# Two-word packed sort records, with decoding after the sort, and a re-sequenced ScalarE dense loop

A Trainium2 kernel in raw Bass, reviewed for correctness before it was run.

## The reference

~~~python
import numpy as np
import jax
import jax.numpy as jnp
def _softmax(x, axis=-1):
    return jax.nn.softmax(x, axis=axis)
def _gelu(x):
    return jax.nn.gelu(x, approximate=True)
def _silu(x):
    return jax.nn.silu(x)
def _sigmoid(x):
    return jax.nn.sigmoid(x)
def _layernorm(x, axis=-1, eps=1e-05):
    m = jnp.mean(x, axis=axis, keepdims=True)
    v = jnp.var(x, axis=axis, keepdims=True)
    return (x - m) / jnp.sqrt(v + eps)
def _scatter_add(tgt, idx, src, axis=0):
    return tgt.at[idx].add(src)
def _segment_sum(src, seg, n):
    return jax.ops.segment_sum(src, seg, n)
kernel_name = 'mk_gnn_resnorm_d2_gnn_r64_35e775'
def setup_inputs(seed: int=0):
    np.random.seed(seed)
    _w = jnp.asarray
    def _rec_inputs():
        import jax
        import jax.numpy as jnp
        _gk = jax.random.key(seed)
        x = -0.0002117 + 1 * jax.random.normal(jax.random.fold_in(_gk, 1), (100000, 256), jnp.float32)
        src = jax.random.randint(jax.random.fold_in(_gk, 2), (25000,), 0, 100000, jnp.int32)
        dst = jax.random.randint(jax.random.fold_in(_gk, 3), (25000,), 0, 100000, jnp.int32)
        _o = jnp.argsort(dst, stable=True)
        src = src[_o]
        dst = dst[_o]
        return (x, src, dst)
    x, src, dst = _rec_inputs()
    def _L0_gnn_setup():
        import jax, jax.numpy as jnp
        import numpy as np
        N_NODES = 100000
        N_EDGES = 25000
        D_IN = 256
        D_OUT = 256
        key = jax.random.key(seed)
        k1, k2, k3, k4 = jax.random.split(key, 4)
        x = jax.random.normal(k1, (N_NODES, D_IN), dtype=jnp.float32)
        edge_index = jax.random.randint(k2, (2, N_EDGES), 0, N_NODES, dtype=jnp.int64)
        W = jax.random.normal(k3, (D_OUT, D_IN), dtype=jnp.float32) * (1.0 / np.sqrt(D_IN))
        b = jax.random.normal(k4, (D_OUT,), dtype=jnp.float32) * 0.01
        return {'x': x, 'edge_index': edge_index, 'W': W, 'b': b}
    _L0_gnn_all = _L0_gnn_setup()
    _L0_gnn_in = {k: v for k, v in _L0_gnn_all.items() if k in ('W', 'b')}
    del _L0_gnn_all
    def _L1_gnn_setup():
        import jax, jax.numpy as jnp
        import numpy as np
        N = 100000
        E = 50000
        FIN = 256
        FOUT = 256
        K = 4
        key = jax.random.key(seed)
        k1, k2, k3 = jax.random.split(key, 3)
        x = jax.random.normal(k1, (N, FIN), dtype=jnp.float32)
        edge_index = jax.random.randint(k2, (2, E), 0, N, dtype=jnp.int32)
        stdv = 1.0 / np.sqrt(FIN * K)
        weights = jax.random.uniform(k3, (K, FIN, FOUT), dtype=jnp.float32, minval=-stdv, maxval=stdv)
        return {'x': x, 'edge_index': edge_index, 'weights': weights}
    _L1_gnn_all = _L1_gnn_setup()
    _L1_gnn_in = {k: v for k, v in _L1_gnn_all.items() if k in ('weights',)}
    del _L1_gnn_all
    return {'x': x, 'src': src, 'dst': dst, 'L0_gnn_W': _L0_gnn_in['W'], 'L0_gnn_b': _L0_gnn_in['b'], 'L1_gnn_weights': _L1_gnn_in['weights']}
def reference(x, src, dst, L0_gnn_W, L0_gnn_b, L1_gnn_weights):
    import jax
    import jax.numpy as jnp
    def _L0_gnn_ref(x, edge_index, W, b):
        import jax, jax.numpy as jnp
        import numpy as np
        N_NODES = 100000
        N_EDGES = 25000
        D_IN = 256
        D_OUT = 256
        h = jnp.einsum('nd,od->no', x, W) + b
        row, col = (edge_index[0], edge_index[1])
        msgs = h[col]
        out = jax.ops.segment_sum(msgs, row, num_segments=h.shape[0])
        return out
    def _L1_gnn_ref(x, edge_index, weights):
        import jax, jax.numpy as jnp
        import numpy as np
        N = 100000
        E = 50000
        FIN = 256
        FOUT = 256
        K = 4
        src, dst = (edge_index[0], edge_index[1])
        def spmm(z):
            out = jnp.zeros_like(z).at[dst].add(z[src])
            return out.at[src].add(z[dst])
        zs = [x]
        for _ in range(1, weights.shape[0]):
            x = spmm(x)
            zs.append(x)
        return jnp.einsum('knf,kfo->no', jnp.stack(zs), weights)
    edge_index = jnp.stack([src, dst])
    x = _layernorm(x + _L0_gnn_ref(x, edge_index, L0_gnn_W, L0_gnn_b), axis=-1)
    x = _layernorm(x + _L1_gnn_ref(x, edge_index, L1_gnn_weights), axis=-1)
    return x
_drawn_inputs = setup_inputs
def setup_inputs(seed=0):
    import zlib
    import numpy as np
    out = dict(_drawn_inputs(seed))
    spreads = {}
    factors = {'L0_gnn_b': 8.0}
    for name, (base, spread) in spreads.items():
        noise = np.random.default_rng([zlib.crc32(name.encode()), seed]).standard_normal(out[name].shape)
        drawn = base * np.exp(spread * noise) if base else spread * noise
        out[name] = jnp.asarray(drawn.astype(out[name].dtype))
    for name, factor in factors.items():
        out[name] = (out[name] * factor).astype(out[name].dtype)
    return out
~~~

## The kernel before

This version passed the check below.

Parts that the change does not touch are left out, as marked.

~~~python
from contextlib import ExitStack
import concourse.bass as bass
from concourse import mybir
ALU = mybir.AluOpType
ACT = mybir.ActivationFunctionType
F32 = mybir.dt.float32
I32 = mybir.dt.int32
P = 128
EPS = 1e-5
def gnn_kernel(nc, x, src, dst, w0, b0, w1, out):
    N, D = x.shape
    E = src.shape[0]
    K = w1.shape[0]
    C = D // P
    G = 8
    NT = -(-(2 * E) // (P * G)) * G
    NB = NT // G
    A = 4
    PT = NT // A
    FREE = A * P
    LOGF = FREE.bit_length() - 1
    NSORT = P * FREE
    LOGN = NSORT.bit_length() - 1
    FLAG = float(1 << 17)
    PAD = float((1 << 17) - 1)
    SKIP = float(1 << 18)
    EP = 125
    EF = E // EP
    DR = 4 * P
    ND = -(-N // DR)
    DU = 2
    assert D == 256 and K == 4 and EP * EF == E and NT % (A * 1) == 0 and PT <= P
    assert 2 * E <= NT * P <= NSORT and N < PAD and ND == 2 * NB * DU and 2 * EF <= FREE
    with ExitStack() as ctx:
        def sb(name, shape, dt=F32):
            return ctx.enter_context(nc.sbuf_tensor(name, shape, dt))
        def psum(name):
            return ctx.enter_context(nc.psum_tensor(name, [P, 512], F32))
        def sem(name):
            return ctx.enter_context(nc.semaphore(name))
        def dram(name, shape):
            return nc.dram_tensor(name, shape, F32, kind="Internal").ap()
        keys_dram = dram("keys_dram", [P + NSORT + P])
        first_dram = dram("first_dram", [A, PT])
        x1t_dram = dram("x1t_dram", [NB, P, G * D])
        rows_dram = {k: dram(f"r{k}_dram", [NT * P, D]) for k in (3, 2, 1)}
        edge_dram = dram("edge_dram", [NT, 2, D])
        start_dram = nc.dram_tensor("start_dram", [NSORT, 1], I32, kind="Internal").ap()
        ident = sb("ident", [P, P])
        ones = sb("ones", [P, 1])
        eps = sb("eps", [P, 1])
        bias_bc = sb("bias_bc", [P, D])
        w0_in = sb("w0_in", [P, C, D])
        w0t = sb("w0t", [P, C, D])
        wk = sb("wk", [P, K, C, D])
        edge_i = sb("edge_i", [P, 2, FREE], I32)
        sort_a = sb("sort_a", [P, 3, FREE])
        sort_b = sb("sort_b", [P, 3, FREE])
        place_i = sb("place_i", [P, FREE], I32)
        place = sb("place", [P, FREE])
        swap = sb("swap", [P, FREE // 2], I32)
        signs = sb("signs", [P, LOGN - LOGF])
        sign_row = sb("sign_row", [P, LOGN - LOGF, P])
        kbefore = sb("kbefore", [P, FREE])
        kprev = kbefore[:, 0:FREE:P]
        kafter = sb("kafter", [P, A])
        flag_x = sb("flag_x", [P, FREE])
        partner_x = sb("partner_x", [P, FREE])
        begin_x = sb("begin_x", [P, FREE])
        whole_x = sb("whole_x", [P, FREE])
        start_x = sb("start_x", [P, FREE])
        own_id_x = sb("own_id_x", [P, FREE])
        zeros = sb("zeros", [P, FREE])
        carry_a = sb("carry_a", [P, P])
        carry_b = sb("carry_b", [P, P + 1])
        dest_x = sb("dest_x", [P, FREE])
        kcol = sb("kcol", [P, NT])
        flagcol = sb("flagcol", [P, NT])
        wholecol = sb("wholecol", [P, NT])
        index = sb("index", [P, NT + G, 7], I32)
        index_now = sb("index_now", [P, 2, G, 3], I32)
        count = sb("count", [P, NT])
        first_bc = sb("first_bc", [P, A, PT])
        seam_eq = sb("seam_eq", [P, A, A, PT])
# ... lines 85 to 89 left out
        seam_rstd = sb("seam_rstd", [P, A])
        start_now = sb("start_now", [P, 2, G], I32)
        seam_dest = sb("seam_dest", [P, 2, A], I32)
        seam_node = sb("seam_node", [P, A], I32)
        got = sb("got", [P, G, D])
        own = sb("own", [P, G, D])
# ... lines 96 to 133 left out
        signs_copied = sem("signs_copied")
        sort_v = sem("sort_v")
        sort_turned = sem("sort_turned")
        sort_copied = sem("sort_copied")
        keys_out = sem("keys_out")
        keys_back = sem("keys_back")
        first_out = sem("first_out")
        first_back = sem("first_back")
        facts_v = sem("facts_v")
        place_set = sem("place_set")
        table_set = sem("table_set")
        carry_v = sem("carry_v")
        carry_turned = sem("carry_turned")
        facts_done = sem("facts_done")
        facts_turned = sem("facts_turned")
        index_done = sem("index_done")
        seam_facts = sem("seam_facts")
        seam_mask = sem("seam_mask")
        starts_kept = sem("starts_kept")
        idx_ready = sem("idx_ready")
# ... lines 154 to 209 left out
        class Steps:
            def __init__(self, eng, s, base=0):
                self.eng, self.s, self.base, self.n = eng, s, base, 0
            def did(self, ins):
                ins.then_inc(self.s, 1)
                self.n += 1
            def settle(self):
                self.eng.wait_ge(self.s, self.base + self.n)
        def col(t, a, j):
            return t[:, bass.ds(a + j, 1)]
        block = ctx.enter_context(nc.Block())
        def network():
            for k in range(1, LOGN + 1):
                if k < LOGN:
                    yield "flip", k
                if k > LOGF:
                    yield "turn", 0
                    for j in range(k - 1, LOGF - 1, -1):
                        yield "step", 1 << (j - LOGF)
                    yield "turn", 0
                for j in range(min(k, LOGF) - 1, -1, -1):
                    yield "step", 1 << j
                if k < LOGN:
                    yield "flip", k
        STEP_V, FLIP_V = 7, 1
        moves = sum(kind != "flip" for kind, _ in network())
        sort_out = (sort_a, sort_b)[moves % 2]
        SORT_V = sum({"step": STEP_V, "flip": FLIP_V, "turn": 0}[kind] for kind, _ in network()) + 5
        SORT_V0 = 5
        def dense_base(m, u):
            g = m * DU + u
            if isinstance(g, int):
                return max(N - (ND - g) * DR, 0)
            return g * DR + (N - ND * DR)
        def dense_rows(t, m, u):
            return t[bass.ds(dense_base(m, u), DR), :].rearrange("(p g) d -> p (g d)", g=4)
        @block.sync
        def _(sp):
            HP = G // 2
            for h, (node, part) in enumerate(((src, dst), (dst, src))):
                for c, v in enumerate((node, part)):
                    sp.dma_start(edge_i[0:EP, c, h * EF:(h + 1) * EF],
                                 v.rearrange("(p f) -> p f", f=EF)).then_inc(edges_in, 16)
            sp.dma_start(w0_in[:, :, :], w0.rearrange("(c p) d -> p c d", p=P)).then_inc(weights_in, 16)
            sp.dma_start(wk[:, :, :, :], w1.rearrange("k (c p) o -> p k c o", p=P)).then_inc(weights_in, 16)
            sp.dma_start(bias_bc[:, :], b0.partition_broadcast(P)).then_inc(weights_in, 16)
            sp.wait_ge(guard_set, 1)
            sp.dma_start(keys_dram[0:P].rearrange("(a f) -> a f", a=1), kbefore[0:1, 0:P]).then_inc(keys_out, 16)
            sp.dma_start(keys_dram[P + NSORT:].rearrange("(a f) -> a f", a=1), kbefore[0:1, 0:P]).then_inc(keys_out, 16)
            sp.wait_ge(place_set, 1)
            sp.dma_start(start_dram.rearrange("(p f) a -> p (f a)", p=P), place_i[:, :]).then_inc(table_set, 16)
            sp.wait_ge(sort_v, SORT_V)
            sp.dma_start(keys_dram[P:P + NSORT].rearrange("(p f) -> p f", f=FREE),
                         sort_out[:, 0, :]).then_inc(keys_out, 16)
            sp.dma_start(first_dram.rearrange("a p -> p a"), sort_out[0:PT, 0, 0:FREE:P],
                         allow_slow_non_contiguous=True).then_inc(first_out, 16)
            sp.wait_ge(keys_out, 48)
            sp.dma_start(kbefore[:, :], keys_dram[P - 1:P - 1 + NSORT].rearrange("(p f) -> p f", f=FREE)).then_inc(keys_back, 16)
            sp.dma_start(kafter[:, :], keys_dram[2 * P:2 * P + NSORT]
                         .rearrange("(p a f) -> p a f", a=A, f=P)[:, :, 0], allow_slow_non_contiguous=True).then_inc(keys_back, 16)
            sp.wait_ge(first_out, 16)
            sp.dma_start(first_bc[:, :, :], first_dram.partition_broadcast(P)).then_inc(first_back, 16)
            def keys(gb, i):
                if not (isinstance(gb, int) and gb == 0):
                    sp.wait_ge(eq_done, G * gb)
                sp.dma_start(key_bc[:, :, :],
                             keys_dram[bass.ds(P + i * (G * P), G * P)].partition_broadcast(P)
                             ).then_inc(key_in, 16)
            def pair_rows(t, i, q):
                return t[bass.ds(i * (G * P) + 2 * q * P, 2 * P), :].rearrange("(t s) d -> s t d", s=P)
            def pair_x1t(i, q):
                return x1t_dram[bass.ds(i, 1), :, 2 * q * D:(2 * q + 2) * D].rearrange("a p f -> (a p) f")
            def store_x1t(i, q):
                sp.wait_ge(x1t_copied, HP * i + q + 1)
                sp.dma_start(pair_x1t(i, q), x1t[:, 2 * q:2 * q + 2, :]).then_inc(x1t_out[q], 16)
            def load_x1t(s, i, q):
                gb = s * NB + i
                if isinstance(gb, int) and gb == NB:
                    sp.wait_ge(x1_done, HP * NB)
                else:
                    sp.wait_ge(got_used, G * (gb - 1) + 2 * q + 2)
                sp.dma_start(own[:, 2 * q:2 * q + 2, :], pair_x1t(i, q)).then_inc(x1t_in[q], 16)
# ... lines 292 to 360 left out
            for s in (1, 2, 3):
# ... lines 362 to 364 left out
                if s < 3:
# ... lines 366 to 368 left out
                    last_rows, first_rows = ev[:, :, P - 1, :], ev[:, :, 0, :]
                else:
                    sp.wait_ge(edge_out, 32 * NB)
                    ev = edge_dram.rearrange("(p a) h d -> p a h d", a=A)
# ... lines 373 to 378 left out
            for j in range(G):
                sp.wait_ge(scattered[j], 16 * NB)
            sp.wait_ge(sm_out, 16 * A * 4)
        @block.gpsimd
        def _(gp):
            gp.memset(ident[:, :], 0.0).then_inc(const_set, 1)
            gp.memset(ones[:, :], 1.0).then_inc(const_set, 1)
            gp.memset(eps[:, :], EPS).then_inc(const_set, 1)
            gp.iota(place_i[:, :], pattern=[[1, FREE]], base=0, channel_multiplier=FREE).then_inc(place_set, 1)
            gp.wait_ge(const_set, 3)
            gp.affine_select(out=ident[:, :], in_=ident[:, :], compare_op=ALU.not_equal, fill=1.0,
                             base=0, pattern=[[-1, P]], channel_multiplier=1).then_inc(const_set, 1)
            gp.wait_ge(seam_facts, 1)
            for a in range(A):
                gp.affine_select(out=seam_eq[0:PT, a, :, :], in_=seam_eq[0:PT, a, :, :], compare_op=ALU.is_gt,
                                 fill=0.0, base=-a, pattern=[[1, A], [A, PT]],
                                 channel_multiplier=-A).then_inc(seam_mask, 1)
            gp.wait_ge(index_done, 1)
            HP = G // 2
            row_bound = {"x": gp.to_reg(N - 1), "slot": gp.to_reg(NT * P - 1), "place": gp.to_reg(NSORT - 1)}
            def take(i, b, fields, nth):
                lo, hi = fields
                gp.tensor_copy(index_now[:, b, :, 0:hi - lo], index[:, bass.ds(G * i, G), lo:hi]).then_inc(idx_ready, 1)
                gp.wait_ge(idx_ready, nth)
                gp.sem_inc(passed_g, 1)
            def gather(dst, table, b, j, f, bound, s):
                gp.indirect_dma_start(dst, None, table, bass.IndirectOffsetOnAxis(index_now[:, b, j, f:f + 1], 0),
                                      bounds_check=row_bound[bound], oob_is_err=False).then_inc(s, 16)
            def seam_scatter(s):
                gp.wait_ge(sm_res, s + 1)
                if s < 3:
                    for q in range(HP):
                        gp.wait_ge(r_out[q], 16 * NB * (s + 1))
                table, h, bound = (out, 1, "x") if s == 3 else (rows_dram[3 - s], 0, "slot")
                for a in range(A):
                    gp.indirect_dma_start(table[:, :], bass.IndirectOffsetOnAxis(seam_dest[0:PT, h, a:a + 1], 0),
                                          seam_res[0:PT, a, :], None, bounds_check=row_bound[bound], oob_is_err=False
                                          ).then_inc(sm_out, 16)
                gp.wait_ge(sm_out, 16 * A * (s + 1))
            def tabulate(i, b, fresh):
# ... lines 419 to 421 left out
                for j in range(G):
                    gp.indirect_dma_start(start_dram[:, :], bass.IndirectOffsetOnAxis(index_now[:, b, j, 0:1], 0),
                                          index_now[:, b, j, 1:2], None, bounds_check=row_bound["place"], oob_is_err=False
                                          ).then_inc(table_out[b], 16)
            gp.wait_ge(table_set, 16)
# ... lines 427 to 474 left out
            def later_stage(s, i, b, wait_half, last=False, do_gather=True, do_scatter=False):
# ... lines 476 to 484 left out
                for j in range(G):
# ... lines 486 to 489 left out
                    if do_scatter:
                        gp.wait_ge(y_done, HP * (i - 1) + j // 2 + 1)
                        gp.sem_inc(passed_g, 1)
                        gp.indirect_dma_start(out[:, :], bass.IndirectOffsetOnAxis(index_now[:, b, j, 1:2], 0),
                                              x1[:, j, :], None, bounds_check=row_bound["x"], oob_is_err=False
                                              ).then_inc(scattered[j], 16)
            for s in (1, 2, 3):
# ... lines 497 to 510 left out
        def _(pe):
# ... lines 512 to 515 left out
                    mm = pe.transpose(bank[0][:, (c * C + o) * P:(c * C + o + 1) * P],
                                      w0_in[:, o, c * P:(c + 1) * P], ident[:, :])
            mm.then_inc(w0_turned, 1)
            pe.wait_ge(signs_set, 1)
            for n in range(LOGN - LOGF):
                mm = pe.transpose(bank[1 + n // 4][:, (n % 4) * P:(n % 4 + 1) * P], sign_row[:, n, :], ident[:, :])
            mm.then_inc(signs_turned, 1)
            pe.wait_ge(w0_copied, 1)
            pe.wait_ge(signs_copied, 2)
            nv, buf, other = SORT_V0, sort_a, sort_b
            for kind, _ in network():
                if kind == "turn":
                    pe.wait_ge(sort_v, nv)
                    for h in range(3):
                        for a in range(A):
                            mm = pe.transpose(bank[h][:, a * P:(a + 1) * P], buf[:, h, a * P:(a + 1) * P], ident[:, :])
                    mm.then_inc(sort_turned, 1)
                nv += {"step": STEP_V, "flip": FLIP_V, "turn": 0}[kind]
                if kind != "flip":
                    buf, other = other, buf
            pe.wait_ge(carry_v, 1)
            pe.transpose(bank[0][:, 0:P], carry_a[:, :], ident[:, :]).then_inc(carry_turned, 1)
            pe.wait_ge(carry_v, 2)
            pe.transpose(bank[1][:, 0:P], carry_b[:, 0:P], ident[:, :]).then_inc(carry_turned, 1)
            pe.wait_ge(facts_done, 1)
            for n, t in enumerate((sort_out[:, 0, :], flag_x, whole_x, partner_x, dest_x, sort_out[:, 1, :], own_id_x, start_x)):
                for a in range(A):
                    mm = pe.transpose(bank[n][:, a * P:(a + 1) * P], t[:, a * P:(a + 1) * P], ident[:, :])
            mm.then_inc(facts_turned, 1)
            pe.wait_ge(index_done, 1)
            HP = G // 2
            def dense_bank(alone, n):
                return bank[(5, 6, 7, 4 if alone else 5)[n]]
            def dense_turn(m, n, alone=False, first=False):
                u, v = n // 2, n % 2
                if v == 0:
                    pe.wait_ge(dx1_done, DU * m + u + 1)
                if n == 3 and not alone:
                    pe.wait_ge(dadded, 4 * m + 1)
                elif not first:
                    pe.wait_ge(dadded, 4 * (m - 1) + (4 if n == 0 and not alone else n + 1))
                for g in (2 * v, 2 * v + 1):
                    for c in range(C):
# ... lines 559 to 704 left out
                seam(s)
        @block.scalar
        def _(act):
            HP = G // 2
            act.wait_ge(w0_turned, 1)
            act.copy(w0t[:, :, :].rearrange("p c d -> p (c d)"), bank[0][:, :]).then_inc(w0_copied, 1)
            act.wait_ge(signs_turned, 1)
            act.copy(signs[:, 0:4], bank[1][:, 0:4 * P:P]).then_inc(signs_copied, 1)
            act.copy(signs[:, 4:LOGN - LOGF], bank[2][:, 0:(LOGN - LOGF - 4) * P:P]).then_inc(signs_copied, 1)
            nv, nturn, ncopy, buf, other = SORT_V0, 0, 0, sort_a, sort_b
            for kind, _ in network():
                if kind == "turn":
                    nturn += 1
                    act.wait_ge(sort_turned, nturn)
                    for h in range(3):
                        act.copy(other[:, h, :], bank[h][:, :]).then_inc(sort_copied, 1)
                    ncopy += 3
                elif kind == "step":
                    act.wait_ge(sort_v, nv)
                    act.wait_ge(sort_copied, ncopy)
                    act.copy(other[:, 1:3, :], buf[:, 1:3, :]).then_inc(sort_copied, 1)
                    ncopy += 1
                nv += {"step": STEP_V, "flip": FLIP_V, "turn": 0}[kind]
                if kind != "flip":
                    buf, other = other, buf
            def copy_pair(dst, q, w):
                act.copy(dst[:, 2 * q:2 * q + 2, :].rearrange("p g d -> p (g d)"), bank[q][:, :]).then_inc(w, 1)
            def first_stage(i, first=False, last=False):
                for q in range(HP):
                    act.wait_ge(got_used, G * i + 2 * q + 2)
# ... lines 735 to 737 left out
                    v = bank[q][:, :].rearrange("p (g c f) -> p c g f", g=2, c=C)
                    act.copy(firsts_t[:, :, bass.ds(G * i + 2 * q, 2)], v[:, :, :, 0]).then_inc(agg_copied, 1)
                    act.copy(lasts_t[:, :, bass.ds(G * i + 2 * q, 2)], v[:, :, :, P - 1]).then_inc(agg_copied, 1)
                act.wait_ge(cnt_done, i + 1)
                act.copy(count[:, bass.ds(G * i, G)], bank[4][:, 0:G]).then_inc(cnt_copied, 1)
                m = i + NB
                dense_copy(m, 0)
                dense_copy(m, 1)
                for q in range(HP):
                    if q == 0:
                        dense_apply(m - 1, 1, 1)
                    elif q == 1:
                        dense_apply(m, 0, 1)
                    elif q == 2:
                        dense_copy(m, 2)
                    act.wait_ge(var_done, HP * i + q + 1)
                    act.activation(rstd[:, 2 * q:2 * q + 2], mv[:, 2 * q:2 * q + 2, 1], ACT.Sqrt, bias=eps[:, :]).then_inc(std_done, 1)
# ... lines 755 to 788 left out
            def dense_root(m, h, u):
                act.wait_ge(dvar[h], DU * m + u + 1)
                act.activation(drstd[:, u, h, :], dmv[:, u, h, :, 1], ACT.Sqrt, bias=eps[:, :]).then_inc(dstd[h], 1)
            def dense_apply(m, h, u):
                act.wait_ge(dscale[h], DU * m + u + 1)
                if h == 0 and not (isinstance(m, int) and m == 0):
                    act.wait_ge(dadded, 4 * (m - 1) + 2 * u + 2)
                t, t_out, done = ((dx, dx1, dx1_done), (dy, dy, dy_done))[h]
# ... lines 797 to 799 left out
                ins.then_inc(done, 1)
            def dense_copy(m, n, alone=False):
                u, v = n // 2, n % 2
                act.wait_ge(dturned, 4 * m + n + 1)
                act.copy(dx1t[:, u, 2 * v:2 * v + 2, :].rearrange("p g d -> p (g d)"),
                         bank[(5, 6, 7, 4 if alone else 5)[n]][:, :]).then_inc(dx1t_copied, 1)
            def seam_first_stage():
                act.wait_ge(sm_rows, 1)
                for c in range(C):
                    act.copy(seam_last[0:PT, :, c * P:(c + 1) * P],
                             bank[c][0:PT, :].rearrange("p (a f) -> p a f", a=A)).then_inc(sm_rows_c, 1)
                v = bank[5][0:PT, :].rearrange("p (a f) -> p a f", a=A)
                act.copy(seam_cnt[0:PT, 0, :], v[:, :, 0]).then_inc(sm_rows_c, 1)
                act.copy(seam_cnt[0:PT, 1, :], v[:, :, P - 1]).then_inc(sm_rows_c, 1)
                seam_root(0)
                act.wait_ge(sm_turned, 1)
                for h in range(2):
                    act.copy(seam_x1t[:, 2 * h:2 * h + 2, :, :].rearrange("p a c f -> p (a c f)"),
                             bank[2 + h][:, 0:2 * C * PT]).then_inc(sm_x1t, 1)
                act.wait_ge(sm_r, 1)
                act.copy(seam_res[0:PT, 0:2, :].rearrange("p a d -> p (a d)"), bank[0][0:PT, :])
                act.copy(seam_res[0:PT, 2:4, :].rearrange("p a d -> p (a d)"), bank[1][0:PT, :]).then_inc(sm_res, 1)
            def seam_root(n):
                act.wait_ge(sm_var, n + 1)
                act.activation(seam_rstd[0:PT, :], seam_mv[0:PT, :, 1], ACT.Sqrt, bias=eps[0:PT, :]).then_inc(sm_std, 1)
            def dense_only(m, last=False):
                dense_copy(m, 2, True)
                dense_copy(m, 3, True)
                dense_root(m, 1, 0)
                dense_root(m + 1, 0, 0)
                dense_apply(m, 1, 0)
                dense_apply(m + 1, 0, 0)
                if not last:
                    dense_copy(m + 1, 0)
                    dense_copy(m + 1, 1)
                dense_root(m, 1, 1)
                dense_root(m + 1, 0, 1)
                if not last:
                    dense_apply(m, 1, 1)
                    dense_apply(m + 1, 0, 1)
            for u in range(DU):
                dense_root(0, 0, u)
            for u in range(DU):
                dense_apply(0, 0, u)
            dense_copy(0, 0)
            dense_copy(0, 1)
            with act.Fori(0, NB - 1) as i:
                dense_only(i)
            dense_only(NB - 1, last=True)
            first_stage(0, first=True)
            with act.Fori(1, NB - 1) as i:
                first_stage(i)
            first_stage(NB - 1, last=True)
            dense_apply(2 * NB - 1, 1, 1)
            seam_first_stage()
            def later_stage(s, i):
                for q in range(HP):
                    rows(s, i, q)
                    if s == 3 and q > 0:
                        root(q - 1, i)
                if s == 3:
                    root(HP - 1, i)
            for s in (1, 2, 3):
                later_stage(s, 0)
                with act.Fori(1, NB) as i:
                    later_stage(s, i)
            seam_root(1)
        @block.vector
        def _(ve):
            HP = G // 2
            ve.memset(sign_row[:, :, :], 1.0).then_inc(facts_v, 1)
            ve.memset(sort_a[:, :, :], PAD).then_inc(facts_v, 1)
            ve.memset(kbefore[0:1, 0:P], -1.0).then_inc(guard_set, 1)
            ve.wait_ge(facts_v, 2)
            for n in range(LOGN - LOGF):
                v = sign_row[:, n, :].rearrange("p (b h j) -> p b h j", h=2, j=1 << n)
                ins = ve.memset(v[:, :, 1, :], -1.0)
            ins.then_inc(signs_set, 1)
            ve.memset(got[:, :, :], 0.0)
            ve.memset(own[:, :, :], 0.0)
            ve.memset(start_now[:, :, :], 0)
            ve.memset(seam_own[:, :, :], 0.0).then_inc(cleared, 1)
            ve.memset(index[:, :, :], int(SKIP)).then_inc(facts_v, 1)
            ve.memset(zeros[:, :], 0.0)
            ve.memset(carry_b[:, 0:1], 0.0)
            ve.wait_ge(edges_in, 64)
            sv = Steps(ve, sort_v)
            sv.did(ve.tensor_copy(sort_a[0:EP, 0, 0:2 * EF], edge_i[0:EP, 0, 0:2 * EF]))
            sv.did(ve.tensor_scalar(sort_a[0:EP, 2, 0:EF], edge_i[0:EP, 1, 0:EF], FLAG, None, ALU.add))
            sv.did(ve.tensor_copy(sort_a[0:EP, 2, EF:2 * EF], edge_i[0:EP, 1, EF:2 * EF]))
            ve.wait_ge(place_set, 1)
            sv.did(ve.tensor_scalar(sort_a[0:EP, 1, 0:EF], place_i[0:EP, 0:EF], float(EF), None, ALU.add))
            sv.did(ve.tensor_scalar(sort_a[0:EP, 1, EF:2 * EF], place_i[0:EP, EF:2 * EF], float(-EF), None, ALU.add))
            ve.wait_ge(signs_copied, 2)
            ncopy, buf, other = 0, sort_a, sort_b
            for kind, arg in network():
                sv.settle()
                if kind == "turn":
                    ncopy += 3
                elif kind == "flip":
                    ve.wait_ge(sort_copied, ncopy)
                    if arg < LOGF:
                        v = buf[:, 0, :].rearrange("p (b h j) -> p b h j", h=2, j=1 << arg)[:, :, 1, :]
                        sv.did(ve.tensor_scalar(v, v, -1.0, None, ALU.mult))
                    else:
                        sv.did(ve.tensor_scalar(buf[:, 0, :], buf[:, 0, :], signs[:, arg - LOGF:arg - LOGF + 1], None, ALU.mult))
                else:
                    ve.wait_ge(sort_copied, ncopy)
                    lo, hi = (buf[:, :, :].rearrange("p w (b h j) -> p w b h j", h=2, j=arg)[:, :, :, h, :] for h in range(2))
                    olo, ohi = (other[:, :, :].rearrange("p w (b h j) -> p w b h j", h=2, j=arg)[:, :, :, h, :] for h in range(2))
                    m = swap[:, :].rearrange("p (b j) -> p b j", j=arg)
                    sv.did(ve.tensor_tensor(m, lo[:, 0], hi[:, 0], ALU.is_gt))
                    sv.did(ve.tensor_tensor(olo[:, 0], lo[:, 0], hi[:, 0], ALU.min))
                    sv.did(ve.tensor_tensor(ohi[:, 0], lo[:, 0], hi[:, 0], ALU.max))
                    ncopy += 1
                    ve.wait_ge(sort_copied, ncopy)
                    sv.settle()
                    for w in (1, 2):
                        sv.did(ve.copy_predicated(olo[:, w], m, hi[:, w]))
                        sv.did(ve.copy_predicated(ohi[:, w], m, lo[:, w]))
                if kind != "flip":
                    buf, other = other, buf
            assert sv.n == SORT_V and buf is sort_out
            fv = Steps(ve, facts_v, 3)
            key, partner_id, pay = (sort_out[:, w, :] for w in range(3))
            sv.settle()
            fv.did(ve.tensor_scalar(flag_x[:, :], pay, FLAG, None, ALU.is_ge))
            fv.did(ve.tensor_scalar(own_id_x[:, :], partner_id, float(EF), None, ALU.add))
            fv.did(ve.tensor_copy(place[:, :], place_i[:, :]))
            fv.settle()
            fv.did(ve.scalar_tensor_tensor(partner_x[:, :], flag_x[:, :], -FLAG, pay, ALU.mult, ALU.add))
            fv.did(ve.scalar_tensor_tensor(own_id_x[:, :], flag_x[:, :], float(-2 * EF), own_id_x[:, :], ALU.mult, ALU.add))
            ve.wait_ge(keys_back, 32)
            fv.did(ve.tensor_tensor(begin_x[:, :], key, kbefore[:, :], ALU.not_equal))
            for a in range(A):
                sl = slice(a * P, (a + 1) * P)
                fv.did(ve.tensor_scalar(whole_x[:, sl], key[:, sl], kafter[:, a:a + 1], None, ALU.not_equal))
            fv.settle()
            fv.did(ve.tensor_tensor(whole_x[:, :], whole_x[:, :], begin_x[:, :], ALU.mult))
            fv.did(ve.tensor_tensor(start_x[:, :], begin_x[:, :], place[:, :], ALU.mult))
            fv.settle()
            fv.did(ve.tensor_tensor_scan(begin_x[:, :], zeros[:, :], start_x[:, :], 0.0, ALU.add, ALU.max))
            fv.settle()
            ve.tensor_scalar(carry_a[:, :], zeros[:, 0:P], begin_x[:, FREE - 1:FREE], None, ALU.add).then_inc(carry_v, 1)
            ve.wait_ge(carry_turned, 1)
            ve.tensor_tensor_scan(carry_b[:, 1:P + 1], zeros[:, 0:P], bank[0][:, 0:P], 0.0, ALU.add, ALU.max).then_inc(carry_v, 1)
            ve.wait_ge(carry_turned, 2)
            fv.did(ve.tensor_copy(carry_a[:, 0:1], bank[1][:, 0:1]))
            fv.settle()
            fv.did(ve.tensor_scalar(start_x[:, :], begin_x[:, :], carry_a[:, 0:1], None, ALU.max))
            fv.did(ve.tensor_scalar(dest_x[:, :], key, SKIP, None, ALU.add))
            fv.settle()
            ve.scalar_tensor_tensor(dest_x[:, :], whole_x[:, :], -SKIP, dest_x[:, :], ALU.mult, ALU.add
                                    ).then_inc(facts_done, 1)
            kf, kl = key[:, 0:FREE:P], key[:, P - 1:FREE:P]
            fv.did(ve.tensor_tensor(seam_a[:, :], kf, kprev, ALU.is_equal))
            fv.did(ve.tensor_tensor(seam_b[:, :], kf, kl, ALU.is_equal))
            fv.did(ve.tensor_tensor(seam_d[:, :], kf, kafter[:, :], ALU.is_equal))
            fv.settle()
            fv.did(ve.tensor_tensor(seam_b[:, :], seam_b[:, :], seam_d[:, :], ALU.mult))
            fv.settle()
            fv.did(ve.tensor_scalar(seam_b[:, :], seam_b[:, :], -1.0, 1.0, ALU.mult, ALU.add))
            fv.settle()
            fv.did(ve.tensor_tensor(seam_a[:, :], seam_a[:, :], seam_b[:, :], ALU.mult))
            fv.did(ve.tensor_scalar(seam_d[:, :], kf, SKIP, None, ALU.add))
            fv.settle()
            fv.did(ve.scalar_tensor_tensor(seam_dest[:, 1, :], seam_a[:, :], -SKIP, seam_d[:, :], ALU.mult, ALU.add))
            fv.settle()
            fv.did(ve.tensor_scalar(seam_d[:, :], start_x[:, 0:FREE:P], SKIP, None, ALU.add))
# ... lines 969 to 983 left out
            for field, n in ((0, 6), (1, 7), (2, 3), (3, 0), (4, 5)):
                ve.tensor_copy(tiles(index[:, 0:NT, field]), by_tile(n))
            ve.tensor_copy(tiles(index[:, G:NT + G, 6]), by_tile(4)).then_inc(index_done, 1)
            ve.wait_ge(index_done, 1)
            def equal(gb, i, flagged, js=range(G)):
                for j in js:
# ... lines 990 to 993 left out
                    if flagged:
                        ve.tensor_scalar(eq[:, j, :], key_bc[:, j, :], kcol[:, bass.ds(G * i + j, 1)],
                                         flagcol[:, bass.ds(G * i + j, 1)], ALU.is_equal, ALU.mult).then_inc(eq_done, 1)
                    else:
                        ve.tensor_scalar(eq[:, j, :], key_bc[:, j, :], kcol[:, bass.ds(G * i + j, 1)],
                                         None, ALU.is_equal).then_inc(eq_done, 1)
            def plain_wait():
                ve.sem_inc(passed_v, 1)
            def dense_stats(m, h, u, alone=False):
                if h == 0:
                    ve.wait_ge(dx_in[u], 16 * m + 16)
                else:
                    if not (isinstance(m, int) and m == 0):
                        ve.wait_ge(dy_out[u], 16 * m)
                    for v in range(2):
                        ve.wait_ge(dmul, 4 * m + 2 * u + v + 1)
                        n = 2 * u + v
                        ve.tensor_tensor(dy[:, u, 2 * v:2 * v + 2, :].rearrange("p g d -> p (g d)"),
                                         dx1[:, u, 2 * v:2 * v + 2, :].rearrange("p g d -> p (g d)"),
                                         bank[(5, 6, 7, 4 if alone else 5)[n]][:, :], ALU.add).then_inc(dadded, 1)
                    ve.wait_ge(dadded, 4 * m + 2 * u + 2)
                t = (dx, dy)[h]
# ... lines 1016 to 1023 left out
            def dense_scales(m, h, u):
# ... lines 1025 to 1027 left out
                ve.scalar_tensor_tensor(dshift[:, u, h, :], dmv[:, u, h, :, 0], -1.0, drstd[:, u, h, :],
                                        ALU.mult, ALU.mult).then_inc(dscale[h], 1)
            def dense_only(m):
                for u in range(DU):
# ... lines 1032 to 1121 left out
            for c in range(C):
                ve.tensor_tensor(seam_agg[:, c, :, :], bank[2 + c][:, 0:A * PT].rearrange("p (a q) -> p a q", a=A),
                                 firsts_t[:, c, :].rearrange("p (q a) -> p a q", a=A), ALU.add).then_inc(sm_agg, 1)
            ve.tensor_tensor(seam_cn[0:PT, :], bank[4][0:PT, 0:A], seam_cnt[0:PT, 0, :], ALU.add).then_inc(sm_agg, 1)
            ve.wait_ge(sm_agg, C + 1)
            ve.wait_ge(sm_own, 16 * A)
# ... lines 1128 to 1195 left out
_INS = ["x", "src", "dst", "L0_gnn_W", "L0_gnn_b", "L1_gnn_weights"]
_OUTS = [((100000, 256), "float32")]
def kernel(**inputs):
# ... lines 1199 to 1204 left out
    for name in _INS:
        a = _np.ascontiguousarray(inputs[name])
        arrays[f"in_{name}_dram"] = a
        args.append(nc.dram_tensor(f"in_{name}_dram", a.shape, _mybir.dt.from_np(a.dtype), kind="ExternalInput").ap())
    for i, (shape, dtype) in enumerate(_OUTS):
        dt = _mybir.dt.from_np(_np.dtype(dtype))
        args.append(nc.dram_tensor(f"out_{i}_dram", shape, dt, kind="ExternalOutput").ap())
# ... lines 1212 to 1215 left out
~~~

## The change

The sort carried three fp32 words per edge end: node, partner edge id, and flagged partner node. The change packs these into two exact fp32 integers, `node*PH + partner//PL` and `(partner%PL)*2E + edge_place - OFF`, so the sort carries a third less payload. After the network, VectorE divides the words back into node, partner and edge id, with a one-off correction that does not depend on the rounding mode. ScalarE's dense loop is also rotated, and it applies the next block's first normalisation before the current block's second one so that TensorE gets its input earlier.

~~~diff
--- before.py
+++ after.py
@@ -20,18 +20,19 @@
     FREE = A * P
     LOGF = FREE.bit_length() - 1
     NSORT = P * FREE
     LOGN = NSORT.bit_length() - 1
-    FLAG = float(1 << 17)
-    PAD = float((1 << 17) - 1)
+    PH = (1 << 24) // (N + 1)
+    PL = -(-(N + 1) // PH)
+    OFF = float(1 << 24)
     SKIP = float(1 << 18)
     EP = 125
     EF = E // EP
     DR = 4 * P
     ND = -(-N // DR)
     DU = 2
     assert D == 256 and K == 4 and EP * EF == E and NT % (A * 1) == 0 and PT <= P
-    assert 2 * E <= NT * P <= NSORT and N < PAD and ND == 2 * NB * DU and 2 * EF <= FREE
+    assert 2 * E <= NT * P <= NSORT and PL * 2 * E <= 1 << 25 and N < SKIP and ND == 2 * NB * DU and 2 * EF <= FREE
     with ExitStack() as ctx:
         def sb(name, shape, dt=F32):
             return ctx.enter_context(nc.sbuf_tensor(name, shape, dt))
         def psum(name):
@@ -53,10 +54,14 @@
         w0_in = sb("w0_in", [P, C, D])
         w0t = sb("w0t", [P, C, D])
         wk = sb("wk", [P, K, C, D])
         edge_i = sb("edge_i", [P, 2, FREE], I32)
-        sort_a = sb("sort_a", [P, 3, FREE])
-        sort_b = sb("sort_b", [P, 3, FREE])
+        edge_place = sb("edge_place", [P, 2 * EF], I32)
+        sort_a = sb("sort_a", [P, 2, FREE])
+        sort_b = sb("sort_b", [P, 2, FREE])
+        quotient = sb("quotient", [P, FREE], I32)
+        remainder = sb("remainder", [P, FREE])
+        above = sb("above", [P, FREE])
         place_i = sb("place_i", [P, FREE], I32)
         place = sb("place", [P, FREE])
         swap = sb("swap", [P, FREE // 2], I32)
         signs = sb("signs", [P, LOGN - LOGF])
@@ -140,8 +145,9 @@
         first_out = sem("first_out")
         first_back = sem("first_back")
         facts_v = sem("facts_v")
         place_set = sem("place_set")
+        keys_done = sem("keys_done")
         table_set = sem("table_set")
         carry_v = sem("carry_v")
         carry_turned = sem("carry_turned")
         facts_done = sem("facts_done")
@@ -230,13 +236,13 @@
                 for j in range(min(k, LOGF) - 1, -1, -1):
                     yield "step", 1 << j
                 if k < LOGN:
                     yield "flip", k
-        STEP_V, FLIP_V = 7, 1
+        STEP_V, FLIP_V = 5, 1
         moves = sum(kind != "flip" for kind, _ in network())
         sort_out = (sort_a, sort_b)[moves % 2]
-        SORT_V = sum({"step": STEP_V, "flip": FLIP_V, "turn": 0}[kind] for kind, _ in network()) + 5
-        SORT_V0 = 5
+        PACK_V = 9
+        SORT_V = PACK_V + sum({"step": STEP_V, "flip": FLIP_V, "turn": 0}[kind] for kind, _ in network())
         def dense_base(m, u):
             g = m * DU + u
             if isinstance(g, int):
                 return max(N - (ND - g) * DR, 0)
@@ -255,11 +261,11 @@
             sp.dma_start(bias_bc[:, :], b0.partition_broadcast(P)).then_inc(weights_in, 16)
             sp.wait_ge(guard_set, 1)
             sp.dma_start(keys_dram[0:P].rearrange("(a f) -> a f", a=1), kbefore[0:1, 0:P]).then_inc(keys_out, 16)
             sp.dma_start(keys_dram[P + NSORT:].rearrange("(a f) -> a f", a=1), kbefore[0:1, 0:P]).then_inc(keys_out, 16)
-            sp.wait_ge(place_set, 1)
+            sp.wait_ge(place_set, 2)
             sp.dma_start(start_dram.rearrange("(p f) a -> p (f a)", p=P), place_i[:, :]).then_inc(table_set, 16)
-            sp.wait_ge(sort_v, SORT_V)
+            sp.wait_ge(keys_done, 1)
             sp.dma_start(keys_dram[P:P + NSORT].rearrange("(p f) -> p f", f=FREE),
                          sort_out[:, 0, :]).then_inc(keys_out, 16)
             sp.dma_start(first_dram.rearrange("a p -> p a"), sort_out[0:PT, 0, 0:FREE:P],
                          allow_slow_non_contiguous=True).then_inc(first_out, 16)
@@ -384,8 +390,9 @@
             gp.memset(ident[:, :], 0.0).then_inc(const_set, 1)
             gp.memset(ones[:, :], 1.0).then_inc(const_set, 1)
             gp.memset(eps[:, :], EPS).then_inc(const_set, 1)
             gp.iota(place_i[:, :], pattern=[[1, FREE]], base=0, channel_multiplier=FREE).then_inc(place_set, 1)
+            gp.iota(edge_place[:, :], pattern=[[E, 2], [1, EF]], base=0, channel_multiplier=EF).then_inc(place_set, 1)
             gp.wait_ge(const_set, 3)
             gp.affine_select(out=ident[:, :], in_=ident[:, :], compare_op=ALU.not_equal, fill=1.0,
                              base=0, pattern=[[-1, P]], channel_multiplier=1).then_inc(const_set, 1)
             gp.wait_ge(seam_facts, 1)
@@ -521,13 +528,13 @@
                 mm = pe.transpose(bank[1 + n // 4][:, (n % 4) * P:(n % 4 + 1) * P], sign_row[:, n, :], ident[:, :])
             mm.then_inc(signs_turned, 1)
             pe.wait_ge(w0_copied, 1)
             pe.wait_ge(signs_copied, 2)
-            nv, buf, other = SORT_V0, sort_a, sort_b
+            nv, buf, other = PACK_V, sort_a, sort_b
             for kind, _ in network():
                 if kind == "turn":
                     pe.wait_ge(sort_v, nv)
-                    for h in range(3):
+                    for h in range(2):
                         for a in range(A):
                             mm = pe.transpose(bank[h][:, a * P:(a + 1) * P], buf[:, h, a * P:(a + 1) * P], ident[:, :])
                     mm.then_inc(sort_turned, 1)
                 nv += {"step": STEP_V, "flip": FLIP_V, "turn": 0}[kind]
@@ -710,20 +717,20 @@
             act.copy(w0t[:, :, :].rearrange("p c d -> p (c d)"), bank[0][:, :]).then_inc(w0_copied, 1)
             act.wait_ge(signs_turned, 1)
             act.copy(signs[:, 0:4], bank[1][:, 0:4 * P:P]).then_inc(signs_copied, 1)
             act.copy(signs[:, 4:LOGN - LOGF], bank[2][:, 0:(LOGN - LOGF - 4) * P:P]).then_inc(signs_copied, 1)
-            nv, nturn, ncopy, buf, other = SORT_V0, 0, 0, sort_a, sort_b
+            nv, nturn, ncopy, buf, other = PACK_V, 0, 0, sort_a, sort_b
             for kind, _ in network():
                 if kind == "turn":
                     nturn += 1
                     act.wait_ge(sort_turned, nturn)
-                    for h in range(3):
+                    for h in range(2):
                         act.copy(other[:, h, :], bank[h][:, :]).then_inc(sort_copied, 1)
-                    ncopy += 3
+                    ncopy += 2
                 elif kind == "step":
                     act.wait_ge(sort_v, nv)
                     act.wait_ge(sort_copied, ncopy)
-                    act.copy(other[:, 1:3, :], buf[:, 1:3, :]).then_inc(sort_copied, 1)
+                    act.copy(other[:, 1, :], buf[:, 1, :]).then_inc(sort_copied, 1)
                     ncopy += 1
                 nv += {"step": STEP_V, "flip": FLIP_V, "turn": 0}[kind]
                 if kind != "flip":
                     buf, other = other, buf
@@ -822,28 +829,28 @@
             def seam_root(n):
                 act.wait_ge(sm_var, n + 1)
                 act.activation(seam_rstd[0:PT, :], seam_mv[0:PT, :, 1], ACT.Sqrt, bias=eps[0:PT, :]).then_inc(sm_std, 1)
             def dense_only(m, last=False):
-                dense_copy(m, 2, True)
-                dense_copy(m, 3, True)
                 dense_root(m, 1, 0)
                 dense_root(m + 1, 0, 0)
+                dense_apply(m + 1, 0, 0)
                 dense_apply(m, 1, 0)
-                dense_apply(m + 1, 0, 0)
                 if not last:
                     dense_copy(m + 1, 0)
                     dense_copy(m + 1, 1)
                 dense_root(m, 1, 1)
                 dense_root(m + 1, 0, 1)
                 if not last:
+                    dense_apply(m + 1, 0, 1)
                     dense_apply(m, 1, 1)
-                    dense_apply(m + 1, 0, 1)
+                    dense_copy(m + 1, 2, True)
+                    dense_copy(m + 1, 3, True)
             for u in range(DU):
                 dense_root(0, 0, u)
             for u in range(DU):
                 dense_apply(0, 0, u)
-            dense_copy(0, 0)
-            dense_copy(0, 1)
+            for n in range(4):
+                dense_copy(0, n, True)
             with act.Fori(0, NB - 1) as i:
                 dense_only(i)
             dense_only(NB - 1, last=True)
             first_stage(0, first=True)
@@ -867,9 +874,10 @@
         @block.vector
         def _(ve):
             HP = G // 2
             ve.memset(sign_row[:, :, :], 1.0).then_inc(facts_v, 1)
-            ve.memset(sort_a[:, :, :], PAD).then_inc(facts_v, 1)
+            ve.memset(sort_a[:, 0, :], float((N + 1) * PH - 1))
+            ve.memset(sort_a[:, 1, :], float(PL * 2 * E - 1) - OFF).then_inc(facts_v, 1)
             ve.memset(kbefore[0:1, 0:P], -1.0).then_inc(guard_set, 1)
             ve.wait_ge(facts_v, 2)
             for n in range(LOGN - LOGF):
                 v = sign_row[:, n, :].rearrange("p (b h j) -> p b h j", h=2, j=1 << n)
@@ -883,20 +891,31 @@
             ve.memset(zeros[:, :], 0.0)
             ve.memset(carry_b[:, 0:1], 0.0)
             ve.wait_ge(edges_in, 64)
             sv = Steps(ve, sort_v)
-            sv.did(ve.tensor_copy(sort_a[0:EP, 0, 0:2 * EF], edge_i[0:EP, 0, 0:2 * EF]))
-            sv.did(ve.tensor_scalar(sort_a[0:EP, 2, 0:EF], edge_i[0:EP, 1, 0:EF], FLAG, None, ALU.add))
-            sv.did(ve.tensor_copy(sort_a[0:EP, 2, EF:2 * EF], edge_i[0:EP, 1, EF:2 * EF]))
-            ve.wait_ge(place_set, 1)
-            sv.did(ve.tensor_scalar(sort_a[0:EP, 1, 0:EF], place_i[0:EP, 0:EF], float(EF), None, ALU.add))
-            sv.did(ve.tensor_scalar(sort_a[0:EP, 1, EF:2 * EF], place_i[0:EP, EF:2 * EF], float(-EF), None, ALU.add))
+            node, partner = edge_i[0:EP, 0, 0:2 * EF], edge_i[0:EP, 1, 0:2 * EF]
+            q, r, up = (t[0:EP, 0:2 * EF] for t in (quotient, remainder, above))
+            sv.did(ve.tensor_scalar(q, partner, 0.5, 1.0 / PL, ALU.add, ALU.mult))
+            sv.settle()
+            sv.did(ve.scalar_tensor_tensor(r, q, float(-PL), partner, ALU.mult, ALU.add))
+            sv.settle()
+            sv.did(ve.tensor_scalar(up, r, 0.0, None, ALU.is_lt))
+            sv.settle()
+            sv.did(ve.scalar_tensor_tensor(r, up, float(PL), r, ALU.mult, ALU.add))
+            sv.did(ve.tensor_tensor(up, q, up, ALU.subtract))
+            sv.settle()
+            sv.did(ve.scalar_tensor_tensor(sort_a[0:EP, 0, 0:2 * EF], node, float(PH), up, ALU.mult, ALU.add))
+            ve.wait_ge(place_set, 2)
+            sv.did(ve.tensor_scalar(up, edge_place[0:EP, :], -OFF, None, ALU.add))
+            sv.settle()
+            sv.did(ve.scalar_tensor_tensor(sort_a[0:EP, 1, 0:2 * EF], r, float(2 * E), up, ALU.mult, ALU.add))
+            sv.did(ve.tensor_copy(place[:, :], place_i[:, :]))
             ve.wait_ge(signs_copied, 2)
             ncopy, buf, other = 0, sort_a, sort_b
             for kind, arg in network():
                 sv.settle()
                 if kind == "turn":
-                    ncopy += 3
+                    ncopy += 2
                 elif kind == "flip":
                     ve.wait_ge(sort_copied, ncopy)
                     if arg < LOGF:
                         v = buf[:, 0, :].rearrange("p (b h j) -> p b h j", h=2, j=1 << arg)[:, :, 1, :]
@@ -913,23 +932,47 @@
                     sv.did(ve.tensor_tensor(ohi[:, 0], lo[:, 0], hi[:, 0], ALU.max))
                     ncopy += 1
                     ve.wait_ge(sort_copied, ncopy)
                     sv.settle()
-                    for w in (1, 2):
-                        sv.did(ve.copy_predicated(olo[:, w], m, hi[:, w]))
-                        sv.did(ve.copy_predicated(ohi[:, w], m, lo[:, w]))
+                    sv.did(ve.copy_predicated(olo[:, 1], m, hi[:, 1]))
+                    sv.did(ve.copy_predicated(ohi[:, 1], m, lo[:, 1]))
                 if kind != "flip":
                     buf, other = other, buf
             assert sv.n == SORT_V and buf is sort_out
             fv = Steps(ve, facts_v, 3)
-            key, partner_id, pay = (sort_out[:, w, :] for w in range(3))
+            key, pay = (sort_out[:, w, :] for w in range(2))
             sv.settle()
-            fv.did(ve.tensor_scalar(flag_x[:, :], pay, FLAG, None, ALU.is_ge))
-            fv.did(ve.tensor_scalar(own_id_x[:, :], partner_id, float(EF), None, ALU.add))
-            fv.did(ve.tensor_copy(place[:, :], place_i[:, :]))
-            fv.settle()
-            fv.did(ve.scalar_tensor_tensor(partner_x[:, :], flag_x[:, :], -FLAG, pay, ALU.mult, ALU.add))
-            fv.did(ve.scalar_tensor_tensor(own_id_x[:, :], flag_x[:, :], float(-2 * EF), own_id_x[:, :], ALU.mult, ALU.add))
+            def divide(value, guess, unit, start, digit):
+                fv.did(ve.tensor_scalar(quotient[:, :], value, guess, 1.0 / unit, ALU.add, ALU.mult))
+                fv.settle()
+                if start:
+                    fv.did(ve.tensor_scalar(remainder[:, :], quotient[:, :], -unit, start, ALU.mult, ALU.add))
+                    fv.settle()
+                    fv.did(ve.tensor_tensor(value, remainder[:, :], value, ALU.add))
+                else:
+                    fv.did(ve.scalar_tensor_tensor(value, quotient[:, :], -unit, value, ALU.mult, ALU.add))
+                fv.settle()
+                fv.did(ve.tensor_scalar(above[:, :], value, 0.0, None, ALU.is_lt))
+                fv.settle()
+                fv.did(ve.scalar_tensor_tensor(above[:, :], value, unit, above[:, :], ALU.is_ge, ALU.subtract))
+                fv.settle()
+                fv.did(ve.scalar_tensor_tensor(value, above[:, :], -unit, value, ALU.mult, ALU.add))
+                return ve.tensor_tensor(digit, quotient[:, :], above[:, :], ALU.add)
+            fv.did(ve.tensor_copy(partner_x[:, :], key))
+            fv.settle()
+            divide(partner_x[:, :], 0.0, float(PH), 0.0, key).then_inc(keys_done, 1)
+            ve.wait_ge(keys_done, 1)
+            fv.did(divide(pay, OFF, float(2 * E), OFF, own_id_x[:, :]))
+            fv.settle()
+            fv.did(ve.scalar_tensor_tensor(partner_x[:, :], partner_x[:, :], float(PL), own_id_x[:, :], ALU.mult, ALU.add))
+            fv.did(ve.tensor_scalar(flag_x[:, :], pay, float(E), None, ALU.is_lt))
+            fv.did(ve.tensor_scalar(above[:, :], key, float(N), None, ALU.is_ge))
+            fv.settle()
+            fv.did(ve.scalar_tensor_tensor(own_id_x[:, :], above[:, :], SKIP, pay, ALU.mult, ALU.add))
+            fv.settle()
+            fv.did(ve.scalar_tensor_tensor(pay, flag_x[:, :], float(2 * E), own_id_x[:, :], ALU.mult, ALU.add))
+            fv.settle()
+            fv.did(ve.tensor_scalar(pay, pay, float(-E), None, ALU.add))
             ve.wait_ge(keys_back, 32)
             fv.did(ve.tensor_tensor(begin_x[:, :], key, kbefore[:, :], ALU.not_equal))
             for a in range(A):
                 sl = slice(a * P, (a + 1) * P)
~~~

## The check

The check is the build for the chip, then a run in the instruction-level simulator with its race detector on. The run must end, and the outputs must be finite and agree with the reference within bounds. The ways it can end:

A. it passes
B. a data race: two accesses to the same memory (SBUF, PSUM or DRAM) that nothing orders, a PSUM bank conflict among them
C. a semaphore race: a wait that different increments can meet, or an increment or clear that is not ordered with a wait and can change what the wait sees
D. deadlock or hang: instructions wait on each other for ever, whether the build finds the cycle, the simulator stops, or the run times out
E. NaN or inf turns up in an output or on the way
F. wrong values: finite, but they differ from the reference by more than the check allows
G. a read of memory that was never written or still holds another tile's data, or an access out of bounds
H. the build refuses the kernel: no space, an operand or instruction that the hardware rules do not allow, or a check of the builder such as low-precision accumulation
I. the chip stops the program with an error

## The review, before the run

**Packing range.** N=100000 gives PH = 2^24 // 100001 = 167 and PL = 599.
- The largest real key is 99999·167+166 = 16,699,999, and the pad is 16,700,166. Both are below 2^24.
- The low word spans −16,777,216 to 13,172,783. The product `r*2E` reaches 29.9M, but it is a multiple of 16 and therefore exact. The sum is back within 2^24.
- Negation in flips, min/max, copies and fp32 transposes all keep these integers.

**Division.** In the pack, the 0.5 bias leaves a margin of 8e-4 against an error near 2e-5. Truncation is then right, and rounding to nearest is repaired by `is_lt`.
- The first decode has an error below 0.014 on a quotient of 1e5. `above` is −1, 0 or 1 and repairs either direction.
- In the second decode, `pay+OFF` may round by 1, which moves the quotient by 2e-5. The remainder is rebuilt exactly as (OFF − q·50000) + pay.

**Pads.** They decode to node 100000, partner 166·599+598 = 100032 and place 49999.
- Node and partner exceed the bound N−1.
- The own id gets SKIP from `key >= N`, giving 312143. The partner id becomes 287143. Both exceed NSORT−1.
- The flag is 0.

**Edge ids.** `edge_place` is h·25000 + p·200 + f. `pay < E` marks the src half, as FLAG did. The partner id is own ± E, and the table index covers 0..49999 of 65536. The iota pattern 2×200 fills 400 columns, and its step of 25000 fits 16 bits.

**Counts.**
- The pack makes nine `sv.did` calls, and PACK_V is 9.
- A step makes 3+2 = 5, and STEP_V is 5.
- A turn adds 2 to `sort_copied` on both ScalarE and VectorE, and TensorE transposes 2 words.
- `facts_v` base 3 still holds: only the second `sort_a` memset increments, and the engine completes in order.
- `place_set` receives two increments, and both visible waiters ask for 2.

**Key export.** `divide(..., key).then_inc(keys_done, 1)` is the last write of word 0. SP waits for `keys_done` before both DMAs. `pay` is written last before `facts_done`, which gates the TensorE transposes.

**Scratch buffers.** `quotient`, `remainder` and `above` are fully rewritten before each decode read. The `keys_done` wait separates the two decodes.

**Dense loop.** The copies keep the order (m,0)…(m,3). Moving copies 2 and 3 to the end of the previous trip, with a four-copy prologue, gives the same ScalarE sequence as before. Only the two `dense_apply` calls swap.
- `dense_apply(m + 1, 0, u)` still waits for `dadded` 4m+2u+2 before overwriting `dx1`.
- Both roots precede both applies, so VectorE can issue both scales.
- `dx1t` reuse is covered by `dturned`, which follows `dadded`, which follows `dmul`.
- No cycle appears, though the VectorE, SP and part of the TensorE code is not shown.

**Space.** The sort buffers shrink by 4096 B per partition. The new tensors take 1600+3·2048 = 7744 B, a net rise of about 3.6 KB. The visible tensors plus estimates for the hidden ones leave room below 208 KiB, but the hidden list prevents a proof.

**Operand types.** Several VectorE operations mix int32 and fp32 inputs, and one has int32 in and out with fractional immediates. VectorE computes in fp32 and converts integers, so these should hold.

**Least trust.** `up` is reused in the pack without `sv.settle()`. `tensor_tensor(up, q, up, ALU.subtract)` directly follows an instruction that reads `up`. `tensor_scalar(up, edge_place…)` follows the key write that reads `up`, and the `place_set` wait between them does not order them. Both are write-after-read on one in-order engine. The Trainium skill's VectorE page reports stale data for same-engine read-after-write, and every such pair here is settled. An earlier instruction consumes its input before a later one's output lands, so this should be accepted. A detector that required a semaphore even here would flag it first.

A 67%, B 13%, C 1%, D 4%, E 1%, F 5%, G 1%, H 7%, I 1%
Forecast: A.

## The result

The version failed with a data race.

~~~text
RaceCondition: Single-core race (core 0)
WRITE(above) without proper synchronization with prior op READ(above) which is DVE instruction #24, but this WRITE is only synchronized with DVE instructions through #23.
Prior Instruction I-4326 : DVE TensorScalarPtr wait:S[sort_v]>=5 out=[dt.float32@sort_a_set:[[1024, 125], [1, 400]]] in=[dt.int32@edge_i_set:[[1024, 125], [1, 400]], 167, dt.float32@above_set:[[512, 125], [1, 400]]] op0=AluOpType.mult reverse0=False op1=AluOpType.add reverse1=False apply_transpose=False is_tensor_scalar_addr=False is_scalar_tensor_tensor=True is_tensor_tensor_scan=False negate_second_output=False  update:S[sort_v]++1
Current Instruction I-4328 : DVE TensorScalarPtr wait:S[place_set]>=2 out=[dt.float32@above_set:[[512, 125], [1, 400]]] in=[dt.int32@edge_place_set:[[400, 125], [1, 400]], -16777216] op0=AluOpType.add reverse0=False op1=AluOpType.bypass reverse1=False apply_transpose=False is_tensor_scalar_addr=False is_scalar_tensor_tensor=False is_tensor_tensor_scan=False negate_second_output=False  update:S[sort_v]++1
~~~

## The repair

A later version passed the same check. Against the failing version:

~~~diff
--- before.py
+++ after.py
@@ -895,22 +895,24 @@
             node, partner = edge_i[0:EP, 0, 0:2 * EF], edge_i[0:EP, 1, 0:2 * EF]
             q, r, up = (t[0:EP, 0:2 * EF] for t in (quotient, remainder, above))
             sv.did(ve.tensor_scalar(q, partner, 0.5, 1.0 / PL, ALU.add, ALU.mult))
             sv.settle()
             sv.did(ve.scalar_tensor_tensor(r, q, float(-PL), partner, ALU.mult, ALU.add))
             sv.settle()
             sv.did(ve.tensor_scalar(up, r, 0.0, None, ALU.is_lt))
             sv.settle()
             sv.did(ve.scalar_tensor_tensor(r, up, float(PL), r, ALU.mult, ALU.add))
+            sv.settle()
             sv.did(ve.tensor_tensor(up, q, up, ALU.subtract))
             sv.settle()
             sv.did(ve.scalar_tensor_tensor(sort_a[0:EP, 0, 0:2 * EF], node, float(PH), up, ALU.mult, ALU.add))
             ve.wait_ge(place_set, 2)
+            sv.settle()
             sv.did(ve.tensor_scalar(up, edge_place[0:EP, :], -OFF, None, ALU.add))
             sv.settle()
             sv.did(ve.scalar_tensor_tensor(sort_a[0:EP, 1, 0:2 * EF], r, float(2 * E), up, ALU.mult, ALU.add))
             sv.did(ve.tensor_copy(place[:, :], place_i[:, :]))
             ve.wait_ge(signs_copied, 2)
             ncopy, buf, other = 0, sort_a, sort_b
             for kind, arg in network():
                 sv.settle()
                 if kind == "turn":
~~~

## Which parts matter

Each of these was run through the same check:

- only the part of the repair at lines 904 to 904 (from `sv.did(ve.tensor_tensor(up, q, up, ALU.subtract))`) of the failing version: failed with a data race, as before
- only the part of the repair at lines 908 to 908 (from `sv.did(ve.tensor_scalar(up, edge_place[0:EP, :], -OFF, None, ALU.add))`) of the failing version: passed the check

## Why

The fault lies in two neighbouring VectorE instructions of the new packing code that use the scratch tensor `above` through its slice `up`:

`sv.did(ve.scalar_tensor_tensor(sort_a[0:EP, 0, 0:2 * EF], node, float(PH), up, ALU.mult, ALU.add))`
`ve.wait_ge(place_set, 2)`
`sv.did(ve.tensor_scalar(up, edge_place[0:EP, :], -OFF, None, ALU.add))`

The first reads `up`, which holds `partner//PL`, to form the high word. The third line overwrites the same 125×400 elements with `edge_place - OFF`. This is a write after a read on one engine.

Counting `sv.did` calls from the start of the pack: quotient 1, remainder 2, `is_lt` 3, remainder fix 4, subtract 5, high word 6. The `sv.settle()` before the high word therefore waits for `sort_v` to reach 5, and the message prints this as `wait:S[sort_v]>=5` on I-4326. That wait proves that the subtract, DVE instruction #23, has finished. The high word is #24.

The overwrite, I-4328, carries only `wait:S[place_set]>=2`. That semaphore is raised by the two GpSimd `iota` instructions, which do not depend on the high word. The last VectorE completion that VectorE has waited for is thus still #23, as the message says: "this WRITE is only synchronized with DVE instructions through #23". The check does not take VectorE program order as ordering here.

The settle at line 908, between the `place_set` wait and the overwrite, removes the fault. With `sv.n` at 6 it waits for `sort_v` to reach 6, which only the completion of the high word can bring about. The read of `above` is then finished before the write starts. This is a real ordering rather than a way round the checker. It adds no increment, so `PACK_V = 9` and every later count stay right. The run with only this part passed.

The settle at line 904, before `sv.did(ve.tensor_tensor(up, q, up, ALU.subtract))`, is not needed for the check. It orders instruction 4's read of `up` before instruction 5's write. It does nothing for instruction 6 against instruction 7, and the run with only this part failed with a data race as before.

The evidence does not settle why the pair at line 904 is accepted. By the same counting, the subtract follows a wait for 3 only, while instruction 4 has read `up`. One visible difference is that the subtract also reads `up`, as an in-place update, whereas the flagged write does not read what it overwrites. Another is that a wait on a foreign semaphore stands between the flagged pair. No run separates these.

A change of another kind would be to write `edge_place - OFF` into a tensor of its own. Not run.

## On a chip

Probably only the checker objects: the Trainium skill's VectorE page describes a pipeline flush between instructions and, for two instructions with no semaphore between them, measures stale data for a same-engine read-after-write, not for a later instruction's write overtaking an earlier one's read. No page promises that order without a semaphore, and the same page says that an instruction which is not held may start earlier, so harm is not excluded. If the write did overtake, some high words would be built from `edge_place - OFF` and the sort keys would be wrong.

## The review in hindsight

The review found the exact pair, and noted that the `place_set` wait "does not order them", but then accepted it with "An earlier instruction consumes its input before a later one's output lands, so this should be accepted." That is an argument about the pipeline, while the check includes a race detector, and nothing showed that the detector accepts program order for a write after a read. The review did add that a detector requiring a semaphore even here would flag the pair first. The review gave the right letter 13% and forecast A.

The passing kernel held a clue. After `seam_dest[:, 1, :]` is computed from `seam_d`, there is an `fv.settle()` before `fv.did(ve.tensor_scalar(seam_d[:, :], start_x[:, 0:FREE:P], SKIP, None, ALU.add))`. That instruction does not read `seam_dest`, and its input `start_x` was settled well before. The only hazard left in the printed lines for this settle to cover is the write after the read of `seam_d`. Set beside it, the unsettled overwrite of `up` stands out.

The review treated the subtract and the overwrite as one case. The runs separate them: only the overwrite was flagged.

## What to carry to other kernels

When a scratch tensor is reused on one engine, check write-after-read as well as read-after-write: a new write that does not itself read what it overwrites should follow a wait that covers the last reader's completion, or an explicit drain. A wait on another engine's semaphore between the two does not count unless the increment that meets it depends, directly or through other waits, on the reader's completion. Compare the count in the last same-engine wait with the number of the last reader; here it was 5 against 6. Program order on an in-order engine may satisfy an argument about the pipeline and still fail the race detector.
